# A change to a kernel

A Trainium2 kernel in raw Bass. Each change is traced through the code before it is run; then its result is given, and at the end why.

## The inputs

From the reference program:

~~~python
kernel_name = 'mk_adj_preln_d4_adj_256_01d9a2'
~~~

The reference program's inputs, by name, type and shape:

~~~text
x: float32 [4096, 256]
adj: int32 [4096, 4096]
L0_gnn_W: float32 [256, 256]
L0_gnn_a_src: float32 [256, 1]
L0_gnn_a_dst: float32 [256, 1]
L0_gnn_W_bcdt: float32 [256, 384]
L0_gnn_b_bcdt: float32 [384]
L0_gnn_abp_w: float32 [128, 256]
L0_gnn_abp_b: float32 [256]
L0_gnn_cp_w: float32 [128, 1]
L0_gnn_cp_b: float32 [1]
L0_gnn_W_hz: float32 [256, 1024]
L0_gnn_b_hz: float32 [1024]
L0_gnn_out_w: float32 [512, 256]
L0_gnn_out_b: float32 [256]
L0_gnn_fe1_w: float32 [256, 512]
L0_gnn_fe1_b: float32 [512]
L0_gnn_fe_ln_g: float32 [512]
L0_gnn_fe_ln_b: float32 [512]
L0_gnn_fe2_w: float32 [512, 256]
L0_gnn_fe2_b: float32 [256]
L0_gnn_A: float32 [128]
L0_gnn_D: float32 [1]
L0_gnn_g1_w: float32 [512, 512]
L0_gnn_g1_b: float32 [512]
L0_gnn_g_ln_g: float32 [512]
L0_gnn_g_ln_b: float32 [512]
L0_gnn_g2_w: float32 [512, 256]
L0_gnn_g2_b: float32 [256]
L0_gnn_ln_g: float32 [256]
L0_gnn_ln_b: float32 [256]
L1_gnn_W: float32 [256, 256]
L1_gnn_b: float32 [256]
L2_gnn_W: float32 [256, 256]
L2_gnn_a: float32 [512, 1]
L3_gnn_Wq: float32 [256, 256]
L3_gnn_Wk: float32 [256, 256]
L3_gnn_Wv: float32 [256, 256]
~~~

## The kernel

This version passes the check below. Parts that the changes do not touch are left out, as marked.

~~~python
import math
from contextlib import ExitStack
import concourse.bass as bass
from concourse import mybir
F32 = mybir.dt.float32
F16 = mybir.dt.float16
BF16 = mybir.dt.bfloat16
U8 = mybir.dt.uint8
I32 = mybir.dt.int32
ALU = mybir.AluOpType
ACT = mybir.ActivationFunctionType
AX_X = mybir.AxisListType.X
# ... lines 13 to 18 left out
R = 4
G = T // R
GW = R * P
K = D // P
S = 128
# ... lines 24 to 34 left out
        self.sem, self.base = sem, START
# ... lines 36 to 42 left out
    def before(self, rnd, stage, i=0, back=1):
# ... lines 44 to 54 left out
        self.sem = sem
    def upto(self, i):
        return i + 1
# ... lines 58 to 74 left out
def build(nc, a, out):
# ... lines 76 to 89 left out
    with top:
        psum = top.enter_context(nc.psum_tensor("bank", [P, 8, 512], F32))
        bank = [psum[:, i, :] for i in range(8)]
# ... lines 93 to 184 left out
        def opening():
            NB = bias_n // P
            with ExitStack() as mem, nc.Block() as block:
# ... lines 188 to 213 left out
                (h_made, hT_hi, wh_kept, first_hi, weights_hi) = early_counts(
                    "opening_h", "opening_hT_hi", "wh_kept", "first_hi", "weights_hi")
                (hT_made, wh_made, v_spread) = early_counts("opening_hT", "opening_wh", "v_spread")
# ... lines 217 to 287 left out
                        pool.wait_ge(moment.sem, moment.upto(3 * g + 2))
                        nc.gpsimd.tensor_tensor(rstd[:, c], ve[:, c], nhalf[:, 0:R], ALU.pow).then_inc(rooted.sem, 1)
                    nc.gpsimd.memset(nhalf[:, :], -0.5).then_inc(zeroed.sem, 1)
                    nc.gpsimd.memset(ident[:, :], 0.0).then_inc(zeroed.sem, 1)
                    nc.gpsimd.memset(arow[:, :], 0.0).then_inc(zeroed.sem, 1)
                    pool.wait_ge(zeroed.sem, zeroed.upto(1))
                    nc.gpsimd.affine_select(out=ident[:, :], in_=ident[:, :], compare_op=ALU.not_equal, fill=1.0,
                                            base=0, pattern=[[-1, P]], channel_multiplier=1).then_inc(made.sem, 1)
                    pool.wait_ge(made.sem, made.upto(0))
                    nc.gpsimd.tensor_copy(ident8[:, :], ident[:, :]).then_inc(made.sem, 1)
                    root(0)
                    root(1)
                    nc.gpsimd.memset(ones[:, :], 1.0).then_inc(zeroed.sem, 1)
                    nc.gpsimd.memset(ones16[:, :], 1.0).then_inc(zeroed.sem, 1)
                    nc.gpsimd.memset(bias3[:, :], 0.0).then_inc(zeroed.sem, 1)
                    root(2)
                    nc.gpsimd.dma_start(mask_d[0:P, :], a["adj"][0:P, :]).then_inc(s_mst[0], 16)
                    for g in range(3, G):
                        root(g)
                @block.scalar
                def _(act):
                    def make_h(g):
                        act.wait_ge(shifted.sem, shifted.upto(g))
                        if g >= 2:
                            act.wait_ge(hT_made.sem, hT_made.upto(g - 2))
                        for r in range(R):
                            n = g * R + r
                            last = nc.scalar.activation(h[g % 2][:, r * D:(r + 1) * D], xg[:, g, r * D:(r + 1) * D],
                                                        ACT.Relu, bias=nb[:, n:n + 1], scale=rstd[:, n:n + 1])
                        last.then_inc(h_made.sem, 1)
                    def make_hT_hi(g):
                        act.wait_ge(hT_made.sem, hT_made.upto(g))
                        if g >= 2:
                            act.wait_ge(wh_made.sem, wh_made.upto((g - 2) * R + R - 1))
                        nc.scalar.copy(hT[g % 2][0][:, :, :], psum[:, 2 * (g % 2):2 * (g % 2) + 2, :]
                                       ).then_inc(hT_hi.sem, 1)
                    def keep_wh(g):
                        act.wait_ge(wh_made.sem, wh_made.upto(g * R + R - 1))
                        nc.scalar.copy(wh[:, g * R * D:(g + 1) * R * D].rearrange("p (r n) -> p r n", r=R),
                                       psum[:, 4:8, 0:D]).then_inc(wh_kept.sem, 1)
                    load(act, first32[:, :, 0:D], a["L0_gnn_W"].rearrange("(k p) n -> p k n", p=P), s_first)
                    load(act, vecs[:, 0:D], a["L0_gnn_a_src"].partition_broadcast(P), s_first)
                    load(act, vecs[:, D:2 * D], a["L0_gnn_a_dst"].partition_broadcast(P), s_first)
                    make_h(0)
                    act.wait_ge(cfolded.sem, cfolded.upto(1))
                    act.wait_ge(folded.sem, folded.upto(2 * K - 1))
                    nc.scalar.copy(first[0][:, :], first32[:, :, :].rearrange("p k n -> p (k n)")).then_inc(first_hi.sem, 1)
                    make_hT_hi(0)
                    make_h(1)
                    for g in range(G):
                        if g + 1 < G:
                            make_hT_hi(g + 1)
                        if g + 2 < G:
                            make_h(g + 2)
                        keep_wh(g)
                        if 2 <= g < 2 + pieces:
                            if g == 2:
                                act.wait_ge(s_w, 16 * len(dense_in))
                            nc.scalar.copy(piece(w_dense[0], g - 2), piece(dense32, g - 2)).then_inc(weights_hi.sem, 1)
                @block.vector
                def _(dve):
                    def moments(g):
                        dve.wait_ge(*x_here(g))
                        for r in range(g * R, (g + 1) * R):
                            last = nc.vector.bn_stats(st[:, r, :], xg[:, g, (r % R) * D:(r % R + 1) * D])
                        last.then_inc(moment.sem, 1)
                        dve.wait_ge(moment.sem, moment.upto(3 * g))
                        for r in range(g * R, (g + 1) * R):
                            last = nc.vector.bn_aggr(mv[:, r, :], st[:, r, :])
                        last.then_inc(moment.sem, 1)
                        dve.wait_ge(moment.sem, moment.upto(3 * g + 1))
                        nc.vector.tensor_scalar(ve[:, g * R:(g + 1) * R], mv[:, g * R:(g + 1) * R, 1], EPS, None, ALU.add
                                                ).then_inc(moment.sem, 1)
                    def shift_row(g):
                        c = slice(g * R, (g + 1) * R)
                        dve.wait_ge(rooted.sem, rooted.upto(g))
                        nc.vector.scalar_tensor_tensor(out=nb[:, c], in0=mv[:, c, 0], scalar=-1.0, in1=rstd[:, c],
                                                       op0=ALU.mult, op1=ALU.mult).then_inc(shifted.sem, 1)
                    def make_hT_lo(g):
                        dve.wait_ge(hT_hi.sem, hT_hi.upto(g))
# ... lines 368 to 374 stand in the diff
                        dve.wait_ge(s_bias, 16 * (2 + len(bias_rows)))
                        nc.vector.tensor_tensor_reduce(
                            out=junk[:, 8, 0:S], in0=bc[:, :], in1=cpw[:, :], scale=1.0, scalar=1.0, op0=ALU.mult,
                            op1=ALU.add, accum_out=kc[:, 1:2]).then_inc(summed_c.sem, 1)
                        nc.vector.tensor_tensor(brow[:, :], brow[:, :], arow[:, :], ALU.add).then_inc(bias_cut.sem, 1)
                        for i in range(3):
                            dve.wait_ge(bias_cut.sem, bias_cut.upto(2 * i))
                            nc.vector.tensor_copy(part[i][:, :], brow[:, :]).then_inc(bias_cut.sem, 1)
                            if i < 2:
                                dve.wait_ge(bias_cut.sem, bias_cut.upto(2 * i + 1))
                                nc.vector.tensor_tensor(brow[:, :], brow[:, :], part[i][:, :], ALU.subtract
                                                        ).then_inc(bias_cut.sem, 1)
                        dve.wait_ge(summed_c.sem, summed_c.upto(0))
                        nc.vector.tensor_tensor(kc[:, 0:1], kc[:, 0:1], kc[:, 1:2], ALU.add).then_inc(summed_c.sem, 1)
                    moments(0)
                    shift_row(0)
                    dve.wait_ge(s_first, 16 * 5)
                    for k in range(K):
                        last = nc.vector.tensor_tensor_reduce(
                            out=junk[:, 4 + k, 0:S], in0=wc[:, k, :], in1=cpw[:, :], scale=1.0, scalar=0.0,
                            op0=ALU.mult, op1=ALU.add, accum_out=vcol[:, k:k + 1])
                        last.then_inc(vfolded.sem, 1)
                    n = 0
                    for k in range(K):
                        for j in range(2):
                            nc.vector.tensor_tensor_reduce(
                                out=junk[:, n, :], in0=first32[:, k, 0:D], in1=vecs[:, (1 - j) * D:(2 - j) * D],
                                scale=1.0, scalar=0.0, op0=ALU.mult, op1=ALU.add,
                                accum_out=first32[:, k, D + j:D + j + 1]).then_inc(folded.sem, 1)
                            n += 1
                    dve.wait_ge(v_spread.sem, v_spread.upto(0))
                    for k in range(K):
                        nc.vector.tensor_tensor_reduce(
                            out=junk[:, 6 + k, :], in0=first32[:, k, 0:D], in1=bank[7][:, 0:D], scale=1.0, scalar=0.0,
                            op0=ALU.mult, op1=ALU.add, accum_out=first32[:, k, D + 2:D + 3]).then_inc(cfolded.sem, 1)
                    moments(1)
                    dve.wait_ge(first_hi.sem, first_hi.upto(0))
                    nc.vector.tensor_tensor(first[1][:, :], first32[:, :, :].rearrange("p k n -> p (k n)"), first[0][:, :],
                                            ALU.subtract).then_inc(first_lo.sem, 1)
                    shift_row(1)
# ... lines 415 to 431 stand in the diff
                def _(pe):
                    def make_hT(g):
                        pe.wait_ge(h_made.sem, h_made.upto(g))
                        if g >= 2:
                            pe.wait_ge(hT_lo.sem, hT_lo.upto(g - 2))
                        for k in range(K):
                            for r in range(R):
                                last = nc.tensor.transpose(bank[2 * (g % 2) + k][:, r * P:(r + 1) * P],
                                                           h[g % 2][:, r * D + k * P:r * D + (k + 1) * P], ident[:, :])
                        last.then_inc(hT_made.sem, 1)
                    def make_wh(g):
# ... lines 443 to 448 stand in the diff
                                     [((hT[g % 2][0][:, k, c], hT[g % 2][1][:, k, c]), w0(k)) for k in range(K)]
                                     ).then_inc(wh_made.sem, 1)
                    pe.wait_ge(made.sem, made.upto(0))
                    pe.wait_ge(vfolded.sem, vfolded.upto(K - 1))
                    for k in range(K):
                        last = nc.tensor.matmul(bank[7][:, k * P:(k + 1) * P], vcol[:, k:k + 1].broadcast_to([P, P]),
                                                ident[:, :], start=True, stop=True)
                    last.then_inc(v_spread.sem, 1)
                    make_hT(0)
                    make_hT(1)
                    pe.wait_ge(first_lo.sem, first_lo.upto(0))
                    for g in range(G):
                        make_wh(g)
                        if g + 2 < G:
                            make_hT(g + 2)
        def first_layer():
            Q = T // R
            MS = 3
            PR = 4
            HR = 8
            HQ = T // 2
            QW = R * GW
            SL = 0.2
            V = value(VA)
            with ExitStack() as mem, nc.Block() as block:
                mask = sb(mem, "mask", [P, MS, QW], U8)
                p32 = sb(mem, "p32", [P, PR, GW], F32)
                ph = sb(mem, "ph", [P, HR, GW], F16)
                pl = sb(mem, "pl", [P, HR, GW], F16)
                gamr = sb(mem, "gamr", [P, 2, GW], F32)
                W32 = sb(mem, "whT32", [P, K, GW], F32)
                whT = [sb(mem, f"whT_{p}", [P, K, GW], F16) for p in ("hi", "lo")]
                hsT = [sb(mem, f"hsT_{p}", [P, K, GW], F16) for p in ("hi", "lo")]
                E = sb(mem, "ex", [P, 2, GW], F32)
                gy = sb(mem, "gy", [P, 2, GW], F32)
                fey = sb(mem, "fey", [P, 2, GW], F32)
                sT = [sb(mem, f"sT_{p}", [P, HK, 2 * P], F16) for p in ("hi", "lo")]
                feT = [sb(mem, f"feT_{p}", [P, HK, 2 * P], F16) for p in ("hi", "lo")]
                cT = [sb(mem, f"cT_{p}", [P, 2 * K, GW], F16) for p in ("hi", "lo")]
                hsr = sb(mem, "hsr", [P, R * D], F32)
                wr = sb(mem, "wr", [P, R * D], F32)
                F = sb(mem, "f", [P, R * D], F32)
                TH = sb(mem, "th", [P, R * D], F32)
                xg = sb(mem, "xg2", [P, R * D], F32)
                ag = sb(mem, "ag", [P, R * D], F32)
                rden = sb(mem, "rden", [P, R], F32)
                dtil = sb(mem, "dtil", [P, T], F32)
                red = sb(mem, "red", [P, 1], F32)
                nmax = sb(mem, "nmax", [P, R], F32)
                esum = sb(mem, "esum", [P, R], F32)
                rsum = sb(mem, "rsum", [P, R], F32)
                def stats_of(name, n):
                    return (sb(mem, f"st_{name}", [P, n, 6], F32), sb(mem, f"mv_{name}", [P, n, 2], F32),
                            sb(mem, f"ve_{name}", [P, n], F32), sb(mem, f"rs_{name}", [P, n], F32),
                            sb(mem, f"nb_{name}", [P, n], F32))
                gst, gmv, gve, grs, gnb = stats_of("g", 2)
                est, emv, eve, ers, enb = stats_of("e", 2)
                fst, fmv, fve, frs, _ = stats_of("f", R)
                xst, xmv, xve, xrs, xnb = stats_of("x", R)
                mT = cT
                ex = E[:, 0, :].rearrange("p (r s) -> p r s", r=R)
                asmbT = [E[:, 1, i * P * 2:(i + 1) * P * 2].bitcast(F16) for i in range(2)]
                (reded, dmaxed, dtiled, lifted, omega_x, v_x, gam_x, omega_s, gam_s, v_col, c1_made) = counts(
                    "d_reduced", "d_max", "d_shifted", "s_lifted", "omega_exp", "v_exp", "gam_exp", "omega_scaled",
                    "gam_scaled", "v_column", "c1_made")
                (d_spread, gam_spread, gam_rowed) = counts("d_spread", "gam_spread", "gam_rowed")
                (weighed, high, low, summed, v_hi, v_lo) = counts(
                    "p_made", "p_hi", "p_lo", "tile_summed", "v_hi", "v_lo")
                (inverted, scaled) = counts("l0_inverted", "l0_scaled")
                (whT_made, whT32ed, whT_hi, whT_lo) = counts("whT_made", "whT32_kept", "whT_hi", "whT_lo")
                (bdt_made, maxed, exed, inv_ex, asmbed) = counts(
                    "bdt_made", "dt_max", "dt_exp", "dt_inverse", "asmb_made")
                (aT_made, aT_hi, aT_lo, ab_made, hsT32ed, hsT_hi, hsT_lo) = counts(
                    "asmbT_made", "asmbT_hi", "asmbT_lo", "ab_made", "hsT32_made", "hsT_hi", "hsT_lo")
                (fe1_made, emoment, erooted, eshifted, feyed, feT_made, fsilued, feT_hi, feT_lo) = counts(
                    "fe1_made", "fe_moments", "fe_root", "fe_shift", "fe_normal", "feT_made",
                    "fe_silu", "feT_hi", "feT_lo")
                (hz_made, hp_made, z_made, multiplied, mT_hi, mT_lo) = counts(
                    "hz_made", "hp_made", "z_made", "hz_multiplied", "mT_hi", "mT_lo")
                (out_made, hs_made, fe2_made, fe2_kept, w_made) = counts(
# ... lines 529 to 1412 left out
        def moments(dve, g, srcs, st, mv, ve, names, ready_all=None):
            if ready_all is not None:
                dve.wait_ge(*ready_all)
                dve.sem_inc(s_pass[0], 1)
            for r, (src, ready) in enumerate(srcs):
                if ready is not None:
                    dve.wait_ge(*ready)
                nc.vector.bn_stats(st[:, r, :], src).then_inc(dve_s.sem, dve_s.one(names[0], r))
            dve.wait_ge(dve_s.sem, dve_s.at(g, names[0], R - 1))
            dve.sem_inc(s_pass[0], 1)
            for r in range(R):
                nc.vector.bn_aggr(mv[:, r, :], st[:, r, :]).then_inc(dve_s.sem, dve_s.one(names[1], r))
            dve.wait_ge(dve_s.sem, dve_s.at(g, names[1], R - 1))
            nc.vector.tensor_scalar(ve[:, :], mv[:, :, 1], EPS, None, ALU.add
                                    ).then_inc(dve_s.sem, dve_s.one(names[2]))
# ... lines 1428 to 1643 left out
        def finish_layer1(mem, ag):
# ... lines 1645 to 1733 left out
            def dve_part(dve, g, q):
# ... lines 1735 to 1738 left out
                if q == 3:
# ... lines 1740 to 1746 left out
                    moments(dve, g, [(row(xo, r), None) for r in range(R)], stx, mvx, vex, ("xs", "xm", "xv"),
# ... lines 1748 to 1788 left out
        def finish_layer2(mem, ag):
# ... lines 1790 to 1845 left out
            def dve_part(dve, g, q):
                if q == 1:
# ... lines 1848 to 1859 left out
                    moments(dve, g, [(row(xo, r), None) for r in range(R)], stx, mvx, vex, ("xs", "xm", "xv"),
# ... lines 1861 to 2209 left out
~~~

## The check

Each version is built for the chip and then run in the instruction-level simulator with its race detector on. The run must end, and the outputs must be finite and agree with the reference within bounds. A version can fail by a data race, a semaphore race, a deadlock, NaN or inf, wrong values, a read of memory that it has not written, or a refusal by the build. The simulator fills memory that was never written with NaN and refuses most reads of bytes that still belong to an earlier tile. The race detector takes semaphore waits and drains, with what follows from them, as order. Queue order serves between TensorE's matmuls and transposes, except in the row-tile case below; on another engine it does not order a compute instruction's write after an earlier compute instruction's read, whatever the distance. It also counts as data races, when nothing orders them, two engines on one PSUM bank and 32-partition quadrant, reads included; two matmuls from different row tiles of one tiling mode into one bank and quadrant; and two Pool instructions in which different Q7 cores both read or both write the same 16 partitions, the cores being counted from each operand's start partition. A wait on an engine's compute instruction covers its earlier compute instructions. Most reads of SBUF or PSUM bytes last written under another tensor's name are refused, padding included.

## Change 1, to the kernel above

~~~diff
--- before.py
+++ after.py
@@ -368,7 +368,7 @@
                         nc.vector.tensor_tensor(hT[g % 2][1][:, :, :], psum[:, 2 * (g % 2):2 * (g % 2) + 2, :],
                                                 hT[g % 2][0][:, :, :], ALU.subtract).then_inc(hT_lo.sem, 1)
                     def take_columns(g):
-                        dve.wait_ge(wh_kept.sem, wh_kept.upto(g))
+                        dve.wait_ge(wh_made.sem, wh_made.upto(g * R + R - 1))
                         nc.vector.tensor_copy(sdc[:, g * R:(g + 1) * R, :], psum[:, 4:8, D:D + 3]
                                               ).then_inc(columns.sem, 1)
                     def cut_bias():
@@ -415,17 +415,19 @@
                     make_hT_lo(0)
                     moments(2)
                     for g in range(G):
+                        if g == 0:
+                            moments(3)
                         if g + 2 < G:
                             shift_row(g + 2)
                         if g + 1 < G:
                             make_hT_lo(g + 1)
+                        take_columns(g)
+                        if g + 4 < G:
+                            moments(g + 4)
                         if 3 <= g < 3 + pieces:
                             dve.wait_ge(weights_hi.sem, weights_hi.upto(g - 3))
                             nc.vector.tensor_tensor(piece(w_dense[1], g - 3), piece(dense32, g - 3),
                                                     piece(w_dense[0], g - 3), ALU.subtract).then_inc(weights_lo.sem, 1)
-                        if g + 3 < G:
-                            moments(g + 3)
-                        take_columns(g)
                         if g == 1:
                             cut_bias()
                 @block.tensor
@@ -443,6 +445,7 @@
                         pe.wait_ge(hT_lo.sem, hT_lo.upto(g))
                         if g:
                             pe.wait_ge(columns.sem, columns.upto(g - 1))
+                            pe.wait_ge(wh_kept.sem, wh_kept.upto(g - 1))
                         for r in range(R):
                             c = slice(r * P, (r + 1) * P)
                             products(pe, bank[4 + r][:, 0:WF],
~~~

### Trace

1. The hunks, in diff order.
 - `take_columns(g)`: the wait changes from `wh_kept.upto(g)` to `wh_made.upto(g * R + R - 1)`. It touches PSUM banks 4 to 7, columns D to D+2, and `sdc`.
 - The vector loop: `moments(3)` is placed at the top of g=0. `take_columns(g)` moves ahead of moments and of the weight piece. `moments(g + 3)` becomes `moments(g + 4)`. The `xg`, `st`, `mv`, `ve`, `moment` and `columns` objects are touched.
 - `make_wh(g)` on the tensor queue: for g>0 it gains a wait on `wh_kept.upto(g - 1)`.

2. Take the changed wait first. The read is `nc.vector.tensor_copy(sdc[...], psum[:, 4:8, D:D + 3])`, which spans all partitions of banks 4 to 7. The other reader of those banks is `keep_wh(g)` on the scalar queue: `nc.scalar.copy(wh[...], psum[:, 4:8, 0:D])`, after `act.wait_ge(wh_made.sem, wh_made.upto(g * R + R - 1))`. With R=4 and g=0 both engines wait for the fourth `wh_made` increment, `upto(3)` = 4. The columns are disjoint, but the banks and quadrants are the same. The Trainium skill's PSUM page says that two engines on one bank and quadrant collide even when both only read disjoint columns. The check counts it as a data race too. Does any other chain order the pair?

3. Direction one: the scalar copy before the vector copy, at g=0. Before `take_columns(0)` the vector queue issues `moments(3)` (waits on x and `moment`), `shift_row(2)` (waits `rooted.upto(2)`), and `make_hT_lo(1)` (waits `hT_hi.upto(1)`). The scalar queue order is `make_hT_hi(0)`, `make_h(1)`, then in the loop `make_hT_hi(1)`, `make_h(2)`, `keep_wh(0)`. The increment `hT_hi` for g=1 comes from an instruction ahead of `keep_wh(0)`, so it does not cover that copy. `rooted` comes from Pool's power on `ve`, which for groups 0 to 2 does not depend on `wh_kept`. The `wh_made` increments for group 0 come from `make_wh(0)`, where the new `wh_kept` wait is skipped because g is 0. This direction is not ordered.

4. Direction two: the vector copy before the scalar copy. `keep_wh(0)` follows `make_h(2)`, which waits `shifted.upto(2)` and `hT_made.upto(0)`. The shift is issued by the vector queue before `take_columns(0)`, so it says nothing of that copy. `hT_made` for group 0 precedes `make_wh(0)` altogether. No `columns` wait stands on the scalar queue in the printed block. This direction is open as well.

5. A middle trip, g=2. `make_wh(2)` waits `columns.upto(1)` and `wh_kept.upto(1)`, ordering the previous readers before the new writes. The group 2 readers again share only `wh_made.upto(11)` = 12. The vector queue's `make_hT_lo(3)` waits `hT_hi.upto(3)`, issued by scalar before `keep_wh(2)`. In the last trip, G-1, neither `make_hT_lo` nor `make_hT_hi` runs, and both queues again share that wait, leaving the pair unordered. The weight wait on `weights_hi.upto(g - 3)` now follows `take_columns(g)`, and at g=3 it covers only scalar work through trip 2.

6. Does the added wait on the tensor queue close the matter? It protects `make_wh(g)` from overwriting what `keep_wh(g - 1)` reads, which the old chain gave through `columns`. That write-after-read is closed. It acts between groups, not between the two readers of one group.

7. Could the reordered moments stall or miscount? Groups 0, 1 and 2 are done before the loop, 3 inside g=0, and g+4 thereafter: 4 at g=0, 5 at g=1, up to G-1. Each is made once and in ascending order, so `moment.upto(3 * g)` keeps its meaning. `shift_row(g + 2)` needs group g+2, done by then. `xg` is indexed by g itself, so no slot is reused by running further ahead. How the x loads are issued is left out.

8. Is there a cycle? `make_wh(1)` waits `columns` 0 and `wh_kept` 0. `keep_wh(0)` needs `shifted` 2, which the vector queue issues before `take_columns(0)`, and `wh_made` 3. `take_columns(0)` needs `wh_made` 3 and `hT_hi` 1, whose producer needs only `hT_made` 1. All of these precede `make_wh(1)`, so the printed lines hold no cycle. Operands are unchanged in shape and memory, so legality is unaltered.

9. Weighing: the moments reordering and the new tensor wait hold up. The relaxed wait in `take_columns` removes the only order between the scalar and vector reads of banks 4 to 7, from g=0 onward. The race detector should report a PSUM bank conflict between `keep_wh` and `take_columns`, before any value is compared.

Verdict before the run: it fails with a data race (chance of passing: 3 in 100).

### Result

The version failed with a data race.

~~~text
PsumBankConflict: PSUM bank conflict (core 0): Activation READ(bank) and the earlier DVE READ(bank) both use PSUM bank 4, partitions 0-31, and nothing orders them: the earlier instruction is DVE instruction #59 and engine Activation is only synchronized with DVE instructions through #57.
Prior Instruction I-308 : DVE TensorCopy wait:S[opening_wh]>=4 out=[dt.float32@sdc_set:[[96, 128], [1, 12]]] in=[dt.float32@bank_set+2304:[[4096, 128], [512, 4], [1, 3]]]  update:S[columns_taken]++1
Current Instruction I-167 : ACT TensorCopy wait:S[opening_wh]>=4 out=[dt.float32@VB_set:[[8256, 128], [1, 1024]]] in=[dt.float32@bank_set+2048:[[4096, 128], [512, 4], [1, 256]]]  update:S[wh_kept]++1
~~~

## Trying a fix

Steps 2 to 4 already found this fault: DVE I-308, the copy into `sdc_set`, and ACT I-167, the copy in `keep_wh`, both wait only for `opening_wh` >= 4 and read bank 4. DVE #59 lies beyond #57, the last one covered. One wait must order the pair; placed on the scalar queue, it keeps the early column read.

~~~diff
--- before.py
+++ after.py
@@ -324,4 +324,5 @@
                     def keep_wh(g):
                         act.wait_ge(wh_made.sem, wh_made.upto(g * R + R - 1))
+                        act.wait_ge(columns.sem, columns.upto(g))
                         nc.scalar.copy(wh[:, g * R * D:(g + 1) * R * D].rearrange("p (r n) -> p r n", r=R),
                                        psum[:, 4:8, 0:D]).then_inc(wh_kept.sem, 1)
~~~

In every group `columns` now puts the vector read before the scalar read, and `wh_kept` holds the next products until the scalar read ends. `take_columns(g)` needs `hT_hi` g+1 and `shifted` g+2, whose scalar work stands ahead of `keep_wh(g)`, and `weights_hi` only from earlier trips, so the printed lines form no cycle. The remaining risk is a left-out load behind `x_here` or `s_bias`, or a left-out user of `columns` that relied on the old direction. Chance of passing: 86 in 100.

The patched version passed the check.

The pass bears out that one wait from vector to scalar orders the readers; the patched version was not run on a chip. It cures the fault and keeps every hunk, but `keep_wh(g)` now stands behind the vector queue's earlier work. By the printed lines, the old wait in `take_columns` would order the pair too, but it would take back the first hunk, and it was not run with the other hunks. The forecast's "whose scalar work" fits `hT_hi` only: `shift_row` on the vector queue increments `shifted`. The loads and other `columns` users were left out.

## Why change 1 failed

The rule, that two engines conflict on one bank and quadrant with reads included, is stated by the check and by the Trainium skill's PSUM page. Before the change, the vector's wait on `wh_kept` ordered the readers. That page measured the hardware error and wrong data for overlapping scalar and vector reads, so on a chip the copies could raise that error and read wrong data when they overlap in time; this kernel was not run on one.

The trace in hindsight. The verdict before the run was right. Step 2 found the shared wait and the shared banks, and steps 3 and 4 decided the case by ruling out an order in each direction; these steps hold. Step 3 relies on `root`, whose first lines are left out, and step 7 leaves the x loads open. The patched version keeps the advanced `moments(3)` and `moments(g + 4)`, the early `take_columns(g)` and the added tensor wait, and its pass settles the doubts of steps 7 and 8 about them in the simulator, together and not one by one. The message shows the first group only, so it says nothing of the later trips traced in step 5.

To carry over. When a wait on another reader of a PSUM bank is replaced by a wait on the bank's producer, check whether it was the only order between the two reading engines. Disjoint columns do not help, and a later wait by the next writer does not order the readers.
